# A change to a kernel

A Trainium2 kernel in Tile. Each change is traced through the code before it is run; then its result is given, and at the end why.

## The inputs

The reference program's inputs, by name, type and shape:

~~~text
x: float32 [2708, 256]
adj: float32 [2708, 2708]
L0_gnn_gat_W: float32 [3, 256, 256]
L0_gnn_gat_a: float32 [3, 512, 1]
L0_gnn_edge_Wih: float32 [768, 256]
L0_gnn_edge_Whh: float32 [768, 256]
L0_gnn_edge_bih: float32 [768]
L0_gnn_edge_bhh: float32 [768]
L0_gnn_node_Wih: float32 [768, 256]
L0_gnn_node_Whh: float32 [768, 256]
L0_gnn_node_bih: float32 [768]
L0_gnn_node_bhh: float32 [768]
L1_gnn_W: float32 [256, 256]
L1_gnn_a_src: float32 [4, 64]
L1_gnn_a_dst: float32 [4, 64]
L1_gnn_bias: float32 [256]
~~~

## The kernel

This version passes the check below.

~~~python
from contextlib import ExitStack
import concourse.bass as bass
import concourse.tile as tile
from concourse import mybir
from concourse.masks import make_identity
from concourse._compat import with_exitstack
F32 = mybir.dt.float32
AF = mybir.ActivationFunctionType
ALU = mybir.AluOpType
AX = mybir.AxisListType
PSUM = bass.MemoryType.PSUM
DRAM = bass.MemoryType.DRAM
P = 128
D = 256
KD = D // P
HEADS0 = 3
HEADS1 = 4
C1 = D // HEADS1
SLOPE = 0.2
NEG0 = -9.0e15
NEG1 = -1.0e30
EPS = 1e-5
CH = 512
@with_exitstack
def tile_adj_resnorm(ctx: ExitStack, tc: tile.TileContext, i: dict, out: bass.AP):
    nc = tc.nc
    x, xT_in, adj, adjT = i["x"], i["xT"], i["adj"], i["adjT"]
    N = x.shape[0]
    NB = (N + P - 1) // P
    NF = N // P
    size = [min(P, N - b * P) for b in range(NB)]
    chunks = [(c, min(CH, N - c)) for c in range(0, N, CH)]
    groups = [list(range(g, min(g + 4, NB))) for g in range(0, NB, 4)]
    def cols(b):
        return slice(b * P, b * P + size[b])
    const = ctx.enter_context(tc.tile_pool(name="const", bufs=1))
    apool = ctx.enter_context(tc.tile_pool(name="adj", bufs=2))
    dram = ctx.enter_context(tc.tile_pool(name="spill", bufs=1, space=DRAM))
    def load_adj(src, b):
        t = apool.tile([P, N], F32, name="arow")
        nc.sync.dma_start(t[: size[b]], src[b * P : b * P + size[b], :])
        return t
    ident = const.tile([P, P], F32, name="ident")
    make_identity(nc, ident)
    off_diag = const.tile([P, P], F32, name="off_diag")
    nc.vector.tensor_scalar(off_diag, ident, -1.0, 1.0, op0=ALU.mult, op1=ALU.add)
    eps = const.tile([P, 1], F32, name="eps")
    nc.vector.memset(eps, EPS)
    diag = const.tile([P, NB], F32, name="diag")
    xn = const.tile([P, NB, D], F32, name="xn")
    nc.scalar.dma_start(xn[:, :NF, :], x[: NF * P, :].rearrange("(b p) d -> p b d", p=P))
    if NF < NB:
        nc.scalar.dma_start(xn[: size[NF], NF, :], x[NF * P :, :])
    sa_dram = dram.tile([P, KD, N], F32, name="sa_dram")
    es_dram = dram.tile([P, KD, N], F32, name="es_dram")
    def load_kd(pool, src, width, name):
        t = pool.tile([P, KD, width], F32, name=name)
        nc.scalar.dma_start(t, src.rearrange("(k p) n -> p k n", p=P))
        return t
    def row_bcast(pool, src, width, name):
        t = pool.tile([P, width], F32, name=name)
        nc.scalar.dma_start(t, bass.AP(tensor=src.tensor, offset=src.offset, ap=[[0, P], [1, width]]))
        return t
    def transposed_into(psum_pool, sb_pool, src, p, g):
        pt = psum_pool.tile([P, 4, P], F32, name="pt")
        for s, b in enumerate(g):
            nc.tensor.transpose(pt[: size[b], s, :p], src[:p, cols(b)], ident[:p, :p])
        qt = sb_pool.tile([P, 4, P], F32, name="qt")
        full = sum(size[b] == P for b in g)
        if full:
            nc.scalar.copy(qt[:, :full, :p], pt[:, :full, :p])
        for s in range(full, len(g)):
            nc.scalar.copy(qt[: size[g[s]], s, :p], pt[: size[g[s]], s, :p])
        return qt
    with tc.tile_pool(name="l0", bufs=1) as l0:
        e_b = l0.tile([P, 2 * HEADS0, N], F32, name="e_b")
        gat_w = l0.tile([P, HEADS0, KD, D], F32, name="gat_w")
        nc.scalar.dma_start(gat_w, i["L0_gnn_gat_W"].rearrange("h (k p) e -> p h k e", p=P))
        with tc.tile_pool(name="e", bufs=1) as ep, tc.tile_pool(name="e_mask", bufs=2) as mp, tc.tile_pool(
            name="e_ps", bufs=1, space=PSUM
        ) as eps_ps, tc.tile_pool(name="e_ps2", bufs=2, space=PSUM) as ps2:
            xT = load_kd(ep, xT_in, N, "xT")
            a_b = row_bcast(ep, i["L0_gnn_gat_a"], HEADS0 * 2 * D, "a_b")
            uw = ep.tile([P, KD, 3 * HEADS0], F32, name="uw")
            junk = ep.tile([P, D], F32, name="junk")
            for h in range(HEADS0):
                for part in range(2):
                    for k in range(KD):
                        c = part * HEADS0 + h
                        a0 = (2 * h + part) * D
                        nc.vector.scalar_tensor_tensor(
                            junk, gat_w[:, h, k, :], 1.0, a_b[:, a0 : a0 + D],
                            op0=ALU.mult, op1=ALU.mult, accum_out=uw[:, k, c : c + 1],
                        )
            nc.vector.tensor_copy(uw[:, :, 2 * HEADS0 :], uw[:, :, :HEADS0])
            u = ep.tile([P, NB, 3 * HEADS0], F32, name="u")
            for b in range(NB):
                p = size[b]
                pu = ps2.tile([P, 512], F32, name="pe")
                for k in range(KD):
                    nc.tensor.matmul(
                        pu[:p, : 3 * HEADS0], lhsT=xT[:, k, cols(b)], rhs=uw[:, k, :],
                        start=(k == 0), stop=(k == KD - 1),
                    )
                nc.scalar.copy(u[:p, b, :], pu[:p, : 3 * HEADS0])
            ne = 2 * HEADS0
            pe = eps_ps.tile([P, len(chunks), CH], F32, name="pe_acc")
            for b in range(NB):
                p = size[b]
                at = load_adj(adjT, b)
                nc.vector.tensor_mul(at[:p, cols(b)], at[:p, cols(b)], off_diag[:p, :p])
                for sign, op in enumerate((ALU.is_gt, ALU.is_lt)):
                    m = mp.tile([P, N], F32, name=f"m{sign}")
                    nc.vector.tensor_scalar(m[:p], at[:p], 0.0, None, op0=op)
                    for n, (c0, w) in enumerate(chunks):
                        nc.tensor.matmul(
                            pe[:ne, n, :w],
                            lhsT=u[:p, b, sign * HEADS0 : sign * HEADS0 + ne],
                            rhs=m[:p, c0 : c0 + w],
                            start=(b == 0 and sign == 0), stop=(b == NB - 1 and sign == 1),
                        )
            e = ep.tile([ne, N], F32, name="e")
            for n, (c0, w) in enumerate(chunks):
                nc.scalar.copy(e[:, c0 : c0 + w], pe[:ne, n, :w])
                nc.vector.scalar_tensor_tensor(
                    e[:, c0 : c0 + w], e[:, c0 : c0 + w], SLOPE, e[:, c0 : c0 + w],
                    op0=ALU.mult, op1=ALU.max,
                )
                for k in range(ne):
                    pb = ps2.tile([P, 512], F32, name="pe")
                    nc.tensor.matmul(
                        pb[:, :w], lhsT=ident[:ne, k : k + 1].to_broadcast([ne, P]),
                        rhs=e[:, c0 : c0 + w], start=True, stop=True,
                    )
                    eng = nc.scalar.copy if k % 2 else nc.vector.tensor_copy
                    eng(e_b[:, k, c0 : c0 + w], pb[:, :w])
        with tc.tile_pool(name="a_mask", bufs=1) as mp, tc.tile_pool(name="a_q", bufs=3) as qp, tc.tile_pool(
            name="a_qt", bufs=3
        ) as tp, tc.tile_pool(name="a_small", bufs=2) as sp, tc.tile_pool(
            name="a_pt", bufs=3, space=PSUM
        ) as ps_t, tc.tile_pool(name="a_pz", bufs=2, space=PSUM) as ps_z, tc.tile_pool(
            name="a_po", bufs=1, space=PSUM
        ) as ps_o:
            def aggregated(src, p):
                pz = ps_z.tile([P, D], F32, name="pz")
                for g in groups:
                    qt = transposed_into(ps_t, tp, src, p, g)
                    for s, b in enumerate(g):
                        nc.tensor.matmul(
                            pz[:p, :], lhsT=qt[: size[b], s, :p], rhs=xn[: size[b], b, :],
                            start=(b == 0), stop=(b == NB - 1),
                        )
                return pz
            for b in range(NB):
                p = size[b]
                a = load_adj(adj, b)
                dj = sp.tile([P, P], F32, name="dj")
                nc.vector.scalar_tensor_tensor(
                    dj[:p, :p], a[:p, cols(b)], 1.0, ident[:p, :p],
                    op0=ALU.mult, op1=ALU.mult, accum_out=diag[:p, b : b + 1],
                )
                nc.vector.tensor_mul(a[:p, cols(b)], a[:p, cols(b)], off_diag[:p, :p])
                not_pos = mp.tile([P, N], F32, name="not_pos")
                nc.vector.tensor_scalar(not_pos[:p], a[:p], 0.0, NEG0, op0=ALU.is_le, op1=ALU.mult)
                not_neg = mp.tile([P, N], F32, name="not_neg")
                nc.vector.tensor_scalar(not_neg[:p], a[:p], 0.0, NEG0, op0=ALU.is_ge, op1=ALU.mult)
                z = sp.tile([P, 1 + HEADS0, D], F32, name="z", bufs=1)
                pz = aggregated(a, p)
                nc.vector.tensor_copy(z[:p, 0, :], pz[:p, :])
                for h in range(HEADS0):
                    q = qp.tile([P, N], F32, name="q")
                    qm = qp.tile([P, N], F32, name="qm", bufs=1)
                    nc.vector.tensor_add(q[:p], not_pos[:p], e_b[:p, h, :])
                    nc.gpsimd.tensor_add(qm[:p], not_neg[:p], e_b[:p, HEADS0 + h, :])
                    nc.vector.tensor_max(q[:p], q[:p], qm[:p])
                    nmax = sp.tile([P, 1], F32, name="nmax")
                    nc.vector.tensor_reduce(nmax[:p], q[:p], AX.X, ALU.max, negate=True)
                    den = sp.tile([P, 1], F32, name="den")
                    nc.scalar.activation(q[:p], q[:p], AF.Exp, bias=nmax[:p], accum_out=den[:p])
                    rden = sp.tile([P, 1], F32, name="rden")
                    nc.vector.reciprocal(rden[:p], den[:p])
                    nc.vector.tensor_mul(q[:p], q[:p], a[:p])
                    pz = aggregated(q, p)
                    nc.vector.tensor_scalar(z[:p, 1 + h, :], pz[:p, :], rden[:p], None, op0=ALU.mult)
                zT = sp.tile([P, 1 + HEADS0, KD, P], F32, name="zT", bufs=1)
                for half in range(2):
                    pt = ps_o.tile([P, 2, KD, P], F32, name="pzt")
                    for s in range(2):
                        for k in range(KD):
                            nc.tensor.transpose(
                                pt[:, s, k, :p], z[:p, 2 * half + s, k * P : (k + 1) * P], ident[:p, :p]
                            )
                    nc.scalar.copy(zT[:, 2 * half : 2 * half + 2, :, :p], pt[:, :, :, :p])
                nc.sync.dma_start(sa_dram[:, :, cols(b)], zT[:, 0, :, :p])
                po = ps_o.tile([P, KD, P], F32, name="po")
                for o in range(KD):
                    for n in range(HEADS0 * KD):
                        h, k = divmod(n, KD)
                        nc.tensor.matmul(
                            po[:, o, :p], lhsT=gat_w[:, h, k, o * P : (o + 1) * P], rhs=zT[:, 1 + h, k, :p],
                            start=(n == 0), stop=(n == HEADS0 * KD - 1),
                        )
                es = sp.tile([P, KD, P], F32, name="es")
                nc.scalar.mul(es[:, :, :p], po[:, :, :p], 1.0 / HEADS0)
                nc.sync.dma_start(es_dram[:, :, cols(b)], es[:, :, :p])
    l1 = ctx.enter_context(tc.tile_pool(name="l1", bufs=1))
    src_b = l1.tile([P, HEADS1, N], F32, name="src_b")
    hh = l1.tile([P, NB, D], F32, name="hh")
    dst = l1.tile([P, NB, HEADS1], F32, name="dst")
    bias_b = row_bcast(l1, i["L1_gnn_bias"], D, "bias_b")
    mv = l1.tile([P, NB, 2], F32, name="mv")
    rstd = l1.tile([P, NB], F32, name="rstd")
    nc.gpsimd.memset(mv, 1.0)
    def stats(pool, y, p, b):
        st = pool.tile([P, nc.vector.BN_STATS_DIM], F32, name="st")
        nc.vector.bn_stats(st[:p], y)
        nc.vector.bn_aggr(mv[:p, b, :], st[:p])
    def rstds(g):
        s = slice(g[0], g[-1] + 1)
        nc.scalar.activation(rstd[:, s], mv[:, s, 1], AF.Sqrt, bias=eps)
        nc.vector.reciprocal(rstd[:, s], rstd[:, s])
    def normed(y, b):
        p = size[b]
        nc.vector.tensor_scalar(
            y, y, mv[:p, b, 0:1], rstd[:p, b : b + 1], op0=ALU.subtract, op1=ALU.mult
        )
    with tc.tile_pool(name="gru", bufs=1) as gp, tc.tile_pool(name="gru_w", bufs=2) as wp, tc.tile_pool(
        name="gru_ps", bufs=6, space=PSUM
    ) as ps, tc.tile_pool(name="gru_pt", bufs=2, space=PSUM) as ps_t:
        xT = load_kd(gp, xT_in, N, "xT1")
        cells = []
        for cell in ("edge", "node"):
            w_i = load_kd(gp, i[f"L0_gnn_{cell}_WihT"], 3 * D, f"{cell}_wi")
            w_h = load_kd(gp, i[f"L0_gnn_{cell}_WhhT"], 3 * D, f"{cell}_wh")
            b_i = gp.tile([P, 3 * KD], F32, name=f"{cell}_bi")
            b_h = gp.tile([P, 3 * KD], F32, name=f"{cell}_bh")
            nc.scalar.dma_start(b_i, i[f"L0_gnn_{cell}_bihT"])
            nc.scalar.dma_start(b_h, i[f"L0_gnn_{cell}_bhhT"])
            b_s = gp.tile([P, 3 * KD], F32, name=f"{cell}_bs")
            nc.vector.tensor_add(b_s, b_i, b_h)
            cells.append((w_i, w_h, b_i, b_h, b_s))
        w1 = gp.tile([P, KD, D + HEADS1], F32, name="w1")
        nc.scalar.dma_start(w1[:, :, :D], i["L1_gnn_W"].rearrange("(k p) n -> p k n", p=P))
        as_b = row_bcast(gp, i["L1_gnn_a_src"], D, "as_b")
        ad_b = row_bcast(gp, i["L1_gnn_a_dst"], D, "ad_b")
        w_src = gp.tile([P, KD, HEADS1], F32, name="w_src")
        for k in range(KD):
            for vec, to in ((as_b, w_src[:, k, :]), (ad_b, w1[:, k, D:])):
                t = wp.tile([P, D], F32, name="wa")
                nc.vector.tensor_mul(t, w1[:, k, :D], vec)
                nc.vector.tensor_reduce(to, t.rearrange("p (h c) -> p h c", h=HEADS1), AX.X, ALU.add)
        for c, (c0, w) in enumerate(chunks):
            cc = slice(c0, c0 + w)
            blocks = [b for b in range(NB) if c0 <= b * P < c0 + w]
            sup = []
            for name, src in (("sa", sa_dram), ("es", es_dram)):
                t = wp.tile([P, KD, CH], F32, name=name)
                nc.sync.dma_start(t[:, :, :w], src[:, :, cc])
                sup.append(t)
            total = wp.tile([P, KD, CH], F32, name="total")
            for n, (w_i, w_h, b_i, b_h, b_s) in enumerate(cells):
                for o in range(KD):
                    def product(gate, terms):
                        pg = ps.tile([P, CH], F32, name="pg")
                        r0 = gate * D + o * P
                        todo = [(wt, v, k) for wt, v in terms for k in range(KD)]
                        for m, (wt, v, k) in enumerate(todo):
                            nc.tensor.matmul(
                                pg[:, :w], lhsT=wt[:, k, r0 : r0 + P], rhs=v[:, k, :],
                                start=(m == 0), stop=(m == len(todo) - 1),
                            )
                        return pg[:, :w]
                    def bias(t, gate):
                        return t[:, gate * KD + o : gate * KD + o + 1]
                    of_s, of_x = (w_i, sup[n][:, :, :w]), (w_h, xT[:, :, cc])
                    pr = product(0, (of_s, of_x))
                    pz = product(1, (of_s, of_x))
                    ph = product(2, (of_x,))
                    pn = product(2, (of_s,))
                    r = wp.tile([P, CH], F32, name="r")[:, :w]
                    z = wp.tile([P, CH], F32, name="z")[:, :w]
                    t = wp.tile([P, CH], F32, name="t")[:, :w]
                    nc.scalar.activation(r, pr, AF.Sigmoid, bias=bias(b_s, 0))
                    nc.scalar.activation(z, pz, AF.Sigmoid, bias=bias(b_s, 1))
                    nc.vector.scalar_tensor_tensor(t, ph, bias(b_h, 2), r, op0=ALU.add, op1=ALU.mult)
                    nc.vector.tensor_add(t, t, pn)
                    nc.scalar.activation(t, t, AF.Tanh, bias=bias(b_i, 2))
                    nc.gpsimd.tensor_sub(r, xT[:, o, cc], t)
                    nc.vector.tensor_mul(r, r, z)
                    if n == 0:
                        nc.vector.tensor_add(total[:, o, :w], r, t)
                    else:
                        nc.vector.tensor_add(r, r, t)
                        nc.vector.tensor_add(total[:, o, :w], total[:, o, :w], r)
            for b in blocks:
                p = size[b]
                pt = ps_t.tile([P, CH], F32, name="ptr")
                for o in range(KD):
                    nc.tensor.transpose(
                        pt[:p, o * P : (o + 1) * P], total[:, o, b * P - c0 : b * P - c0 + p], ident
                    )
                y = xn[:p, b, :]
                nc.vector.scalar_tensor_tensor(y, pt[:p, :D], diag[:p, b : b + 1], y, op0=ALU.mult, op1=ALU.add)
                stats(wp, y, p, b)
            rstds(blocks)
            for b in blocks:
                p = size[b]
                y = xn[:p, b, :]
                normed(y, b)
                pt = ps_t.tile([P, CH], F32, name="ptr")
                for o in range(KD):
                    nc.tensor.transpose(pt[:, o * P : o * P + p], y[:, o * P : (o + 1) * P], ident[:p, :p])
                nc.scalar.copy(
                    xT[:, :, cols(b)], pt[:, : KD * P].rearrange("q (o j) -> q o j", o=KD)[:, :, :p]
                )
                ph = ps_t.tile([P, CH], F32, name="ptr")
                for k in range(KD):
                    nc.tensor.matmul(
                        ph[:p, : D + HEADS1], lhsT=xT[:, k, cols(b)], rhs=w1[:, k, :],
                        start=(k == 0), stop=(k == KD - 1),
                    )
                nc.scalar.copy(hh[:p, b, :], ph[:p, :D])
                nc.vector.tensor_copy(dst[:p, b, :], ph[:p, D : D + HEADS1])
            for h in range(HEADS1):
                pb = ps.tile([P, CH], F32, name="pg")
                for k in range(KD):
                    nc.tensor.matmul(
                        pb[:, :w], lhsT=w_src[:, k, h : h + 1].to_broadcast([P, P]), rhs=xT[:, k, cc],
                        start=(k == 0), stop=(k == KD - 1),
                    )
                nc.scalar.copy(src_b[:, h, cc], pb[:, :w])
    with tc.tile_pool(name="b_mask", bufs=1) as mp, tc.tile_pool(name="b_q", bufs=4) as qp, tc.tile_pool(
        name="b_qt", bufs=3
    ) as tp, tc.tile_pool(name="b_small", bufs=4) as sp, tc.tile_pool(
        name="b_pt", bufs=4, space=PSUM
    ) as ps_t, tc.tile_pool(name="b_po", bufs=2, space=PSUM) as ps_o:
        for g in groups:
            for b in g:
                p = size[b]
                at = load_adj(adjT, b)
                off = mp.tile([P, N], F32, name="off")
                nc.vector.tensor_scalar(off[:p], at[:p], 0.5, NEG1, op0=ALU.is_le, op1=ALU.mult)
                po = ps_o.tile([P, HEADS1, C1], F32, name="po")
                den = sp.tile([P, HEADS1], F32, name="den1")
                for h in range(HEADS1):
                    q = qp.tile([P, N], F32, name="q1")
                    nc.vector.scalar_tensor_tensor(
                        q[:p], src_b[:p, h, :], dst[:p, b, h : h + 1], off[:p], op0=ALU.add, op1=ALU.add
                    )
                    nmax = sp.tile([P, 1], F32, name="nmax1")
                    nc.vector.tensor_reduce(nmax[:p], q[:p], AX.X, ALU.max, negate=True)
                    nc.vector.scalar_tensor_tensor(q[:p], q[:p], SLOPE, q[:p], op0=ALU.mult, op1=ALU.max)
                    nml = sp.tile([P, 1], F32, name="nml")
                    nc.vector.scalar_tensor_tensor(
                        nml[:p], nmax[:p], SLOPE, nmax[:p], op0=ALU.mult, op1=ALU.min
                    )
                    nc.scalar.activation(q[:p], q[:p], AF.Exp, bias=nml[:p], accum_out=den[:p, h : h + 1])
                    for gi in groups:
                        qt = transposed_into(ps_t, tp, q, p, gi)
                        for s, bi in enumerate(gi):
                            nc.tensor.matmul(
                                po[:p, h, :], lhsT=qt[: size[bi], s, :p],
                                rhs=hh[: size[bi], bi, h * C1 : (h + 1) * C1],
                                start=(bi == 0), stop=(bi == NB - 1),
                            )
                nc.vector.reciprocal(den[:p], den[:p])
                y = sp.tile([P, HEADS1, C1], F32, name="y")
                nc.vector.tensor_mul(
                    y[:p], po[:p], den[:p].rearrange("p (h o) -> p h o", o=1).to_broadcast([p, HEADS1, C1])
                )
                y2 = y[:p].rearrange("p h c -> p (h c)")
                nc.vector.tensor_add(y2, y2, bias_b[:p])
                nc.vector.tensor_add(xn[:p, b, :], xn[:p, b, :], y2)
                stats(sp, xn[:p, b, :], p, b)
            rstds(g)
            for b in g:
                p = size[b]
                normed(xn[:p, b, :], b)
                nc.sync.dma_start(out[b * P : b * P + p, :], xn[:p, b, :])
_OUT = ((2708, 256), "float32")
def _laid_out(inputs):
    import numpy as np
    given = {k: np.asarray(v) for k, v in inputs.items()}
    arrays = {k: given[k] for k in ("x", "adj", "L0_gnn_gat_W", "L0_gnn_gat_a")}
    arrays |= {k: v for k, v in given.items() if k.startswith("L1_")}
    arrays["xT"] = given["x"].T
    arrays["adjT"] = given["adj"].T
    for cell in ("edge", "node"):
        for w in ("Wih", "Whh"):
            arrays[f"L0_gnn_{cell}_{w}T"] = given[f"L0_gnn_{cell}_{w}"].T
        for b in ("bih", "bhh"):
            arrays[f"L0_gnn_{cell}_{b}T"] = given[f"L0_gnn_{cell}_{b}"].reshape(-1, P).T
    return {k: np.ascontiguousarray(v) for k, v in arrays.items()}
def kernel(**inputs):
    import numpy as _np
    import concourse.bacc as _bacc
    from concourse.bass_utils import run_bass_kernel_spmd as _run
    nc = _bacc.Bacc("TRN2", target_bir_lowering=False, num_devices=1)
    arrays, args = {}, {}
    for name, a in _laid_out(inputs).items():
        arrays[f"in_{name}_dram"] = a
        args[name] = nc.dram_tensor(f"in_{name}_dram", a.shape, mybir.dt.from_np(a.dtype), kind="ExternalInput").ap()
    out = nc.dram_tensor("out_0_dram", _OUT[0], mybir.dt.from_np(_np.dtype(_OUT[1])), kind="ExternalOutput").ap()
    with tile.TileContext(nc) as tc:
        tile_adj_resnorm(tc, args, out)
    r = _run(nc, [arrays], core_ids=[0])
    return r.results[0]["out_0_dram"]
~~~

## The check

Each version is built for the chip and then run in the instruction-level simulator with its race detector on. The run must end, and the outputs must be finite and agree with the reference within bounds. A version can fail by a data race, a semaphore race, a deadlock, NaN or inf, wrong values, a read of memory that it has not written, or a refusal by the build. The simulator fills memory that was never written with NaN and refuses most reads of bytes that still belong to an earlier tile. Tile gives a tile its slot at its first write; tiles of one tag take their slots in the order in which the code first writes them, while other ready work may be reordered; a deadlock over slots is found when the kernel is built.

## Change 1, to the kernel above

~~~diff
--- before.py
+++ after.py
@@ -5,6 +5,7 @@
 from concourse.masks import make_identity
 from concourse._compat import with_exitstack
 F32 = mybir.dt.float32
+BF16 = mybir.dt.bfloat16
 AF = mybir.ActivationFunctionType
 ALU = mybir.AluOpType
 AX = mybir.AxisListType
@@ -21,8 +22,514 @@
 NEG1 = -1.0e30
 EPS = 1e-5
 CH = 512
+SHIFT0 = 25.0
+REACH0 = 75.0
+REACH1 = 30.0
 @with_exitstack
-def tile_adj_resnorm(ctx: ExitStack, tc: tile.TileContext, i: dict, out: bass.AP):
+def fast_path(ctx: ExitStack, tc: tile.TileContext, i: dict, out: bass.AP, bad: bass.AP):
+    nc = tc.nc
+    x, xT_in, adj, adjT = i["x"], i["xT"], i["adj"], i["adjT"]
+    N = x.shape[0]
+    NB = (N + P - 1) // P
+    NF = N // P
+    size = [min(P, N - b * P) for b in range(NB)]
+    chunks = [(c, min(CH, N - c)) for c in range(0, N, CH)]
+    NC = len(chunks)
+    def blocks_of(c):
+        c0, w = chunks[c]
+        return [b for b in range(NB) if c0 <= b * P < c0 + w]
+    const = ctx.enter_context(tc.tile_pool(name="f_const", bufs=1))
+    tiles = ctx.enter_context(tc.tile_pool(name="f_adj", bufs=8))
+    ps = ctx.enter_context(tc.tile_pool(name="f_ps", bufs=6, space=PSUM))
+    aux = ctx.enter_context(tc.tile_pool(name="f_aux", bufs=2, space=PSUM))
+    def bank():
+        return ps.tile([P, CH], F32, name="acc")
+    def side():
+        return aux.tile([P, CH], F32, name="side")
+    ident = const.tile([P, P], F32, name="f_ident")
+    make_identity(nc, ident)
+    off_diag = const.tile([P, P], F32, name="f_off_diag")
+    nc.vector.tensor_scalar(off_diag, ident, -1.0, 1.0, op0=ALU.mult, op1=ALU.add)
+    eps = const.tile([P, 1], F32, name="f_eps")
+    nc.vector.memset(eps, EPS)
+    shift = const.tile([P, 1], F32, name="f_shift")
+    nc.vector.memset(shift, -SHIFT0)
+    diag = const.tile([P, NB], F32, name="f_diag")
+    low = const.tile([P, NC * NB], F32, name="f_low")
+    nc.gpsimd.memset(low, 0.0)
+    def load_kd(pool, src, width, name):
+        t = pool.tile([P, KD, width], F32, name=name)
+        nc.scalar.dma_start(t, src.rearrange("(k p) n -> p k n", p=P))
+        return t
+    def row_bcast(pool, src, width, name):
+        t = pool.tile([P, width], F32, name=name)
+        nc.scalar.dma_start(t, bass.AP(tensor=src.tensor, offset=src.offset, ap=[[0, P], [1, width]]))
+        return t
+    def load_tile(src, b, c):
+        c0, w = chunks[c]
+        t = tiles.tile([P, CH], F32, name="at")
+        nc.sync.dma_start(t[: size[b], :w], src[b * P : b * P + size[b], c0 : c0 + w])
+        return t
+    def without_diag(t, b, c):
+        if b in blocks_of(c):
+            p, o = size[b], b * P - chunks[c][0]
+            nc.vector.tensor_mul(t[:p, o : o + p], t[:p, o : o + p], off_diag[:p, :p])
+    def split3(pool, pieces, v, p, name):
+        n = v.shape[-1]
+        rest = pool.tile([P, n], F32, name=name)
+        nc.vector.tensor_copy(pieces[:p, 0, :], v)
+        nc.vector.tensor_sub(rest[:p], v, pieces[:p, 0, :])
+        nc.vector.tensor_copy(pieces[:p, 1, :], rest[:p])
+        nc.vector.tensor_sub(rest[:p], rest[:p], pieces[:p, 1, :])
+        nc.vector.tensor_copy(pieces[:p, 2, :], rest[:p])
+    sx = const.tile([P, NC, KD * CH], F32, name="f_sx")
+    def saT(o, c):
+        return sx[:, c, o * CH : o * CH + chunks[c][1]]
+    def xn1(b):
+        c, n = divmod(b, CH // P)
+        return sx[: size[b], c, n * D : (n + 1) * D]
+    xT = const.tile([P, KD, N], F32, name="f_xT")
+    E = const.tile([P, NB, HEADS0], F32, name="f_E")
+    E3 = const.tile([P, NB, 3, HEADS0], BF16, name="f_E3")
+    sum3 = const.tile([3 * HEADS0, HEADS0], F32, name="f_sum3")
+    small = ctx.enter_context(tc.tile_pool(name="f_small", bufs=2))
+    wts = ctx.enter_context(tc.tile_pool(name="f_wts", bufs=1))
+    l1 = ctx.enter_context(tc.tile_pool(name="f_l1", bufs=1))
+    ah = l1.tile([P, NB, D], F32, name="f_ah")
+    A = l1.tile([P, NB, HEADS1], F32, name="f_A")
+    r1 = l1.tile([P, NB, HEADS1], F32, name="f_r1")
+    s_d = l1.tile([P, NB, 2 * HEADS1], F32, name="f_s_d")
+    nc.gpsimd.memset(s_d, 0.0)
+    mv = l1.tile([P, NB, 2], F32, name="f_mv")
+    rstd = l1.tile([P, NB], F32, name="f_rstd")
+    nc.gpsimd.memset(mv, 1.0)
+    xsum = l1.tile([P, KD, NC], F32, name="f_xsum")
+    mid_stack = ctx.enter_context(ExitStack())
+    mid = mid_stack.enter_context(tc.tile_pool(name="f_mid", bufs=1))
+    xn = mid.tile([P, NB, D], F32, name="f_xn")
+    gat_w = mid.tile([P, HEADS0, KD, D], F32, name="f_gat_w")
+    a_stack = ctx.enter_context(ExitStack())
+    ap = a_stack.enter_context(tc.tile_pool(name="f_a", bufs=1))
+    u3 = ap.tile([P, NB, 3, HEADS0], BF16, name="f_u3")
+    e_col = ap.tile([P, NB, HEADS0], F32, name="f_e_col")
+    nc.gpsimd.memset(e_col, 0.0)
+    nc.vector.tensor_add(sum3, ident[: 3 * HEADS0, 0:3], ident[: 3 * HEADS0, 3:6])
+    nc.vector.tensor_add(sum3, sum3, ident[: 3 * HEADS0, 6:9])
+    nc.scalar.dma_start(gat_w, i["L0_gnn_gat_W"].rearrange("h (k p) e -> p h k e", p=P))
+    a_b = row_bcast(ap, i["L0_gnn_gat_a"], HEADS0 * 2 * D, "f_a_b")
+    for b0 in range(0, NF, 7):
+        nc.scalar.dma_start(
+            xn[:, b0 : b0 + 7, :], x[b0 * P : (b0 + 7) * P, :].rearrange("(b p) d -> p b d", p=P)
+        )
+    if NF < NB:
+        nc.scalar.dma_start(xn[: size[NF], NF, :], x[NF * P :, :])
+    nc.scalar.dma_start(xT, xT_in.rearrange("(k p) n -> p k n", p=P))
+    cells = []
+    for cell in ("edge", "node"):
+        w_i = load_kd(mid, i[f"L0_gnn_{cell}_WihT"], 3 * D, f"f_{cell}_wi")
+        w_h = load_kd(mid, i[f"L0_gnn_{cell}_WhhT"], 3 * D, f"f_{cell}_wh")
+        b_i = mid.tile([P, 3 * KD], F32, name=f"f_{cell}_bi")
+        b_h = mid.tile([P, 3 * KD], F32, name=f"f_{cell}_bh")
+        nc.scalar.dma_start(b_i, i[f"L0_gnn_{cell}_bihT"])
+        nc.scalar.dma_start(b_h, i[f"L0_gnn_{cell}_bhhT"])
+        b_s = mid.tile([P, 3 * KD], F32, name=f"f_{cell}_bs")
+        nc.vector.tensor_add(b_s, b_i, b_h)
+        cells.append((w_i, w_h, b_i, b_h, b_s))
+    w1 = wts.tile([P, KD, D + 2 * HEADS1], F32, name="f_w1")
+    nc.scalar.dma_start(w1[:, :, :D], i["L1_gnn_W"].rearrange("(k p) n -> p k n", p=P))
+    as_b = row_bcast(ap, i["L1_gnn_a_src"], D, "f_as_b")
+    ad_b = row_bcast(ap, i["L1_gnn_a_dst"], D, "f_ad_b")
+    bias_b = row_bcast(wts, i["L1_gnn_bias"], D, "f_bias_b")
+    for k in range(KD):
+        for vec, c in ((as_b, D), (ad_b, D + HEADS1)):
+            t = ap.tile([P, D], F32, name="f_wa")
+            nc.vector.tensor_mul(t, w1[:, k, :D], vec)
+            nc.vector.tensor_reduce(
+                w1[:, k, c : c + HEADS1], t.rearrange("p (h c) -> p h c", h=HEADS1), AX.X, ALU.add
+            )
+    uw = ap.tile([P, KD, HEADS0], F32, name="f_uw")
+    junk = ap.tile([P, D], F32, name="f_junk")
+    for h in range(HEADS0):
+        for k in range(KD):
+            nc.vector.scalar_tensor_tensor(
+                junk, gat_w[:, h, k, :], 1.0, a_b[:, 2 * h * D : (2 * h + 1) * D],
+                op0=ALU.mult, op1=ALU.mult, accum_out=uw[:, k, h : h + 1],
+            )
+    for c, (c0, w) in enumerate(chunks):
+        pz = [bank() for _ in range(KD)]
+        masks = []
+        for b in range(NB):
+            p = size[b]
+            at = load_tile(adjT, b, c)
+            if b in blocks_of(c):
+                o = b * P - c0
+                dj = small.tile([P, P], F32, name="dj")
+                nc.vector.scalar_tensor_tensor(
+                    dj[:p, :p], at[:p, o : o + p], 1.0, ident[:p, :p],
+                    op0=ALU.mult, op1=ALU.mult, accum_out=diag[:p, b : b + 1],
+                )
+            without_diag(at, b, c)
+            masks.append(ap.tile([P, CH], BF16, name="mask", bufs=30))
+            nc.vector.tensor_scalar(masks[b][:p, :w], at[:p, :w], 0.0, None, op0=ALU.is_gt)
+            nc.vector.tensor_reduce(low[:p, c * NB + b : c * NB + b + 1], at[:p, :w], AX.X, ALU.min)
+            for o in range(KD):
+                nc.tensor.matmul(
+                    pz[o][:, :w], lhsT=xn[:p, b, o * P : (o + 1) * P], rhs=at[:p, :w],
+                    start=(b == 0), stop=(b == NB - 1),
+                )
+        for o in range(KD):
+            nc.scalar.copy(saT(o, c), pz[o][:, :w])
+        if c == 0:
+            for b in range(NB):
+                p = size[b]
+                pu = side()
+                for k in range(KD):
+                    nc.tensor.matmul(
+                        pu[:p, :HEADS0], lhsT=xT[:, k, b * P : b * P + p], rhs=uw[:, k, :],
+                        start=(k == 0), stop=(k == KD - 1),
+                    )
+                u = small.tile([P, HEADS0], F32, name="u")
+                nc.scalar.copy(u[:p], pu[:p, :HEADS0])
+                split3(small, u3[:, b, :, :], u[:p], p, "u_rest")
+        pe = bank()
+        for b in range(NB):
+            p = size[b]
+            nc.tensor.matmul(
+                pe[: 3 * HEADS0, :w], lhsT=u3[:p, b, :, :].rearrange("p s h -> p (s h)"),
+                rhs=masks[b][:p, :w], start=(b == 0), stop=(b == NB - 1),
+            )
+        e9 = small.tile([P, CH], F32, name="rows", bufs=4)
+        nc.scalar.copy(e9[: 3 * HEADS0, :w], pe[: 3 * HEADS0, :w])
+        bl = blocks_of(c)
+        pc = side()
+        for n, b in enumerate(bl):
+            p, o = size[b], b * P - c0
+            nc.tensor.matmul(
+                pc[:p, n * HEADS0 : (n + 1) * HEADS0], lhsT=e9[: 3 * HEADS0, o : o + p], rhs=sum3,
+                start=True, stop=True,
+            )
+        for n, b in enumerate(bl):
+            p = size[b]
+            nc.vector.tensor_copy(e_col[:p, b, :], pc[:p, n * HEADS0 : (n + 1) * HEADS0])
+    nc.vector.scalar_tensor_tensor(e_col, e_col, SLOPE, e_col, op0=ALU.mult, op1=ALU.max)
+    nc.vector.tensor_scalar(
+        E, e_col, SHIFT0 + REACH0, SHIFT0 - REACH0, op0=ALU.min, op1=ALU.max
+    )
+    nc.scalar.activation(E, E, AF.Exp, bias=shift)
+    for b in range(NB):
+        split3(small, E3[:, b, :, :], E[: size[b], b, :], size[b], "E_rest")
+    worst = const.tile([P, 5], F32, name="f_worst")
+    ef = e_col.rearrange("p b h -> p (b h)")
+    nc.vector.tensor_reduce(worst[:, 0:1], low, AX.X, ALU.min, negate=True)
+    nc.vector.tensor_reduce(worst[:, 1:2], ef, AX.X, ALU.max)
+    nc.vector.tensor_scalar(worst[:, 1:2], worst[:, 1:2], -(SHIFT0 + REACH0), None, op0=ALU.add)
+    nc.vector.tensor_reduce(worst[:, 2:3], ef, AX.X, ALU.min, negate=True)
+    nc.vector.tensor_scalar(worst[:, 2:3], worst[:, 2:3], SHIFT0 - REACH0, None, op0=ALU.add)
+    a_stack.close()
+    def stats(y, p, b):
+        st = small.tile([P, nc.vector.BN_STATS_DIM], F32, name="st")
+        nc.vector.bn_stats(st[:p], y)
+        nc.vector.bn_aggr(mv[:p, b, :], st[:p])
+    def rstds(g):
+        s = slice(g[0], g[-1] + 1)
+        nc.scalar.activation(rstd[:, s], mv[:, s, 1], AF.Sqrt, bias=eps)
+        nc.vector.reciprocal(rstd[:, s], rstd[:, s])
+    def normed(y, b):
+        p = size[b]
+        nc.vector.tensor_scalar(
+            y, y, mv[:p, b, 0:1], rstd[:p, b : b + 1], op0=ALU.subtract, op1=ALU.mult
+        )
+    b_stack = ctx.enter_context(ExitStack())
+    scaled_pool = b_stack.enter_context(tc.tile_pool(name="f_scaled", bufs=2))
+    zp = b_stack.enter_context(tc.tile_pool(name="f_z", bufs=2))
+    gp = b_stack.enter_context(tc.tile_pool(name="f_gru", bufs=2))
+    def heads(c):
+        c0, w = chunks[c]
+        acc = [[bank() for _ in range(KD)] for _ in range(HEADS0)]
+        pd = side()
+        for b in range(NB):
+            p = size[b]
+            at = load_tile(adjT, b, c)
+            without_diag(at, b, c)
+            sc = []
+            for h in range(HEADS0):
+                s = scaled_pool.tile([P, CH], F32, name=f"ae{h}")
+                nc.vector.tensor_scalar(s[:p, :w], at[:p, :w], E[:p, b, h : h + 1], None, op0=ALU.mult)
+                sc.append(s)
+            m = scaled_pool.tile([P, CH], BF16, name="m")
+            nc.vector.tensor_scalar(m[:p, :w], at[:p, :w], 0.0, None, op0=ALU.is_gt)
+            for o in range(KD):
+                for h in range(HEADS0):
+                    nc.tensor.matmul(
+                        acc[h][o][:, :w], lhsT=xn[:p, b, o * P : (o + 1) * P], rhs=sc[h][:p, :w],
+                        start=(b == 0), stop=(b == NB - 1),
+                    )
+            nc.tensor.matmul(
+                pd[: 3 * HEADS0, :w], lhsT=E3[:p, b, :, :].rearrange("p s h -> p (s h)"), rhs=m[:p, :w],
+                start=(b == 0), stop=(b == NB - 1),
+            )
+        d9 = small.tile([P, CH], F32, name="rows", bufs=4)
+        nc.scalar.copy(d9[: 3 * HEADS0, :w], pd[: 3 * HEADS0, :w])
+        return acc, d9
+    def divided(c, acc, d9):
+        w = chunks[c][1]
+        pd = side()
+        nc.tensor.matmul(pd[:HEADS0, :w], lhsT=sum3, rhs=d9[: 3 * HEADS0, :w], start=True, stop=True)
+        rden = small.tile([P, CH], F32, name="rows", bufs=4)
+        nc.vector.tensor_scalar(rden[:HEADS0, :w], pd[:HEADS0, :w], 0.0, None, op0=ALU.is_equal)
+        nc.vector.tensor_add(rden[:HEADS0, :w], rden[:HEADS0, :w], pd[:HEADS0, :w])
+        nc.vector.reciprocal(rden[:HEADS0, :w], rden[:HEADS0, :w])
+        z = zp.tile([P, HEADS0, KD, CH], F32, name="z", bufs=1)
+        for h in range(HEADS0):
+            pb = side()
+            nc.tensor.matmul(
+                pb[:, :w], lhsT=ident[:HEADS0, h : h + 1].to_broadcast([HEADS0, P]),
+                rhs=rden[:HEADS0, :w], start=True, stop=True,
+            )
+            rb = zp.tile([P, CH], F32, name="rb")
+            nc.scalar.mul(rb[:, :w], pb[:, :w], 1.0 / HEADS0)
+            for o in range(KD):
+                nc.vector.tensor_mul(z[:, h, o, :w], acc[h][o][:, :w], rb[:, :w])
+        return z
+    def cells_and_norm(c, z):
+        c0, w = chunks[c]
+        cc = slice(c0, c0 + w)
+        es = gp.tile([P, KD, CH], F32, name="es", bufs=1)
+        for o in range(KD):
+            po = side()
+            for n in range(HEADS0 * KD):
+                h, k = divmod(n, KD)
+                nc.tensor.matmul(
+                    po[:, :w], lhsT=gat_w[:, h, k, o * P : (o + 1) * P], rhs=z[:, h, k, :w],
+                    start=(n == 0), stop=(n == HEADS0 * KD - 1),
+                )
+            nc.scalar.copy(es[:, o, :w], po[:, :w])
+        total = gp.tile([P, KD, CH], F32, name="total", bufs=1)
+        sup = ([saT(o, c) for o in range(KD)], [es[:, o, :w] for o in range(KD)])
+        of_xT = [xT[:, o, cc] for o in range(KD)]
+        for n, (w_i, w_h, b_i, b_h, b_s) in enumerate(cells):
+            for o in range(KD):
+                def product(gate, terms):
+                    pg = side()
+                    r0 = gate * D + o * P
+                    todo = [(wt, v, k) for wt, v in terms for k in range(KD)]
+                    for m, (wt, v, k) in enumerate(todo):
+                        nc.tensor.matmul(
+                            pg[:, :w], lhsT=wt[:, k, r0 : r0 + P], rhs=v[k],
+                            start=(m == 0), stop=(m == len(todo) - 1),
+                        )
+                    return pg[:, :w]
+                def bias(t, gate):
+                    return t[:, gate * KD + o : gate * KD + o + 1]
+                of_s, of_x = (w_i, sup[n]), (w_h, of_xT)
+                r = gp.tile([P, CH], F32, name="r")[:, :w]
+                zt = gp.tile([P, CH], F32, name="zt")[:, :w]
+                t = gp.tile([P, CH], F32, name="t")[:, :w]
+                pr = product(0, (of_x, of_s))
+                nc.scalar.activation(r, pr, AF.Sigmoid, bias=bias(b_s, 0))
+                pz = product(1, (of_x, of_s))
+                nc.scalar.activation(zt, pz, AF.Sigmoid, bias=bias(b_s, 1))
+                ph = product(2, (of_x,))
+                nc.vector.scalar_tensor_tensor(t, ph, bias(b_h, 2), r, op0=ALU.add, op1=ALU.mult)
+                pn = product(2, (of_s,))
+                nc.vector.tensor_add(t, t, pn)
+                nc.scalar.activation(t, t, AF.Tanh, bias=bias(b_i, 2))
+                nc.gpsimd.tensor_sub(r, xT[:, o, cc], t)
+                nc.gpsimd.tensor_mul(r, r, zt)
+                if n == 0:
+                    nc.gpsimd.tensor_add(total[:, o, :w], r, t)
+                else:
+                    nc.gpsimd.tensor_add(r, r, t)
+                    nc.gpsimd.tensor_add(total[:, o, :w], total[:, o, :w], r)
+        bl = blocks_of(c)
+        for b in bl:
+            p = size[b]
+            pt = side()
+            for o in range(KD):
+                nc.tensor.transpose(
+                    pt[:p, o * P : (o + 1) * P], total[:, o, b * P - c0 : b * P - c0 + p], ident
+                )
+            y = xn1(b)
+            nc.vector.scalar_tensor_tensor(
+                y, pt[:p, :D], diag[:p, b : b + 1], xn[:p, b, :], op0=ALU.mult, op1=ALU.add
+            )
+            stats(y, p, b)
+        rstds(bl)
+        for b in bl:
+            p = size[b]
+            y = xn1(b)
+            normed(y, b)
+            pt = side()
+            for o in range(KD):
+                nc.tensor.transpose(pt[:, o * P : o * P + p], y[:, o * P : (o + 1) * P], ident[:p, :p])
+            nc.scalar.copy(
+                xT[:, :, b * P : b * P + p], pt[:, : KD * P].rearrange("q (o j) -> q o j", o=KD)[:, :, :p]
+            )
+        nc.vector.tensor_reduce(xsum[:, :, c], xT[:, :, cc], AX.X, ALU.add)
+    def projections(c):
+        c0, w = chunks[c]
+        bl = blocks_of(c)
+        for b in bl:
+            p = size[b]
+            ph = side()
+            for k in range(KD):
+                nc.tensor.matmul(
+                    ph[:p, : D + 2 * HEADS1], lhsT=xT[:, k, b * P : b * P + p], rhs=w1[:, k, :],
+                    start=(k == 0), stop=(k == KD - 1),
+                )
+            nc.scalar.copy(ah[:p, b, :], ph[:p, :D])
+            nc.vector.tensor_copy(s_d[:p, b, :], ph[:p, D : D + 2 * HEADS1])
+        bs = slice(bl[0], bl[-1] + 1)
+        nc.vector.tensor_scalar(
+            r1[:, bs, :], s_d[:, bs, :HEADS1], REACH1, -REACH1, op0=ALU.min, op1=ALU.max
+        )
+        nc.scalar.activation(A[:, bs, :], r1[:, bs, :], AF.Exp)
+        nc.scalar.activation(r1[:, bs, :], r1[:, bs, :], AF.Exp, scale=SLOPE - 1.0)
+        for b in bl:
+            p = size[b]
+            v = ah[:p, b, :].rearrange("p (h c) -> p h c", h=HEADS1)
+            nc.gpsimd.tensor_mul(
+                v, v, A[:p, b, :].rearrange("p (h o) -> p h o", o=1).to_broadcast([p, HEADS1, C1])
+            )
+    before = None
+    for c in range(NC):
+        acc, d9 = heads(c)
+        z = divided(c, acc, d9)
+        if before is not None:
+            cells_and_norm(*before)
+            projections(before[0])
+        before = (c, z)
+    cells_and_norm(*before)
+    projections(before[0])
+    b_stack.close()
+    mid_stack.close()
+    sf = s_d.rearrange("p b h -> p (b h)")
+    nc.vector.tensor_reduce(worst[:, 3:4], sf, AX.X, ALU.max)
+    nc.vector.tensor_reduce(worst[:, 4:5], sf, AX.X, ALU.min, negate=True)
+    nc.vector.tensor_scalar(worst[:, 3:5], worst[:, 3:5], -REACH1, None, op0=ALU.add)
+    nc.vector.tensor_reduce(bad, worst, AX.X, ALU.max)
+    mp = ctx.enter_context(tc.tile_pool(name="f_m1", bufs=3))
+    qp = ctx.enter_context(tc.tile_pool(name="f_q", bufs=3))
+    sbp = ctx.enter_context(tc.tile_pool(name="f_S", bufs=2))
+    op = ctx.enter_context(tc.tile_pool(name="f_o", bufs=2))
+    xmean = l1.tile([P, KD], F32, name="f_xmean")
+    nc.vector.tensor_reduce(xmean, xsum, AX.X, ALU.add)
+    nc.vector.tensor_scalar(xmean, xmean, 1.0 / N, None, op0=ALU.mult)
+    hmean = l1.tile([P, D], F32, name="f_hmean")
+    pm = side()
+    for k in range(KD):
+        nc.tensor.matmul(
+            pm[:, :D], lhsT=xmean[:, k : k + 1].to_broadcast([P, P]), rhs=w1[:, k, :D],
+            start=(k == 0), stop=(k == KD - 1),
+        )
+    nc.scalar.copy(hmean, pm[:, :D])
+    def on_all_partitions(c):
+        c0, w = chunks[c]
+        pd = side()
+        for k in range(KD):
+            nc.tensor.matmul(
+                pd[:HEADS1, :w], lhsT=w1[:, k, D + HEADS1 :], rhs=xT[:, k, c0 : c0 + w],
+                start=(k == 0), stop=(k == KD - 1),
+            )
+        S = small.tile([P, CH], F32, name="rows", bufs=4)
+        nc.vector.tensor_scalar(
+            S[:HEADS1, :w], pd[:HEADS1, :w], REACH1, -REACH1, op0=ALU.min, op1=ALU.max
+        )
+        nc.scalar.activation(S[:HEADS1, :w], S[:HEADS1, :w], AF.Exp, scale=1.0 - SLOPE)
+        S_b = sbp.tile([P, HEADS1, CH], F32, name="S_b")
+        for h in range(HEADS1):
+            pb = side()
+            nc.tensor.matmul(
+                pb[:, :w], lhsT=ident[:HEADS1, h : h + 1].to_broadcast([HEADS1, P]), rhs=S[:HEADS1, :w],
+                start=True, stop=True,
+            )
+            nc.scalar.copy(S_b[:, h, :w], pb[:, :w])
+        return S_b
+    def attended(c, S_b):
+        w = chunks[c][1]
+        po = [bank() for _ in range(HEADS1 // 2)]
+        pd = bank()
+        for b in range(NB):
+            p = size[b]
+            at = load_tile(adj, b, c)
+            m = mp.tile([P, CH], F32, name="m1")
+            nc.vector.tensor_scalar(m[:p, :w], at[:p, :w], 0.5, None, op0=ALU.is_gt)
+            for h in range(HEADS1):
+                q = qp.tile([P, CH], F32, name=f"q{h}")
+                nc.vector.scalar_tensor_tensor(
+                    q[:p, :w], S_b[:p, h, :w], r1[:p, b, h : h + 1], m[:p, :w], op0=ALU.max, op1=ALU.mult
+                )
+                half = slice(C1 * (h % 2), C1 * (h % 2 + 1))
+                nc.tensor.matmul(
+                    po[h // 2][half, :w], lhsT=ah[:p, b, h * C1 : (h + 1) * C1], rhs=q[:p, :w],
+                    start=(b == 0), stop=(b == NB - 1), skip_group_check=True,
+                )
+                nc.tensor.matmul(
+                    pd[32 * h : 32 * (h + 1), :w], lhsT=A[:p, b, h : h + 1].to_broadcast([p, 32]),
+                    rhs=q[:p, :w], start=(b == 0), stop=(b == NB - 1), skip_group_check=True,
+                )
+        o = op.tile([P, 3, CH], F32, name="o")
+        for n, t in enumerate((*po, pd)):
+            nc.scalar.copy(o[:, n, :w], t[:, :w])
+        return o
+    def finished(c, o):
+        c0 = chunks[c][0]
+        bl = blocks_of(c)
+        for b in bl:
+            p, at = size[b], b * P - c0
+            pt = side()
+            for n in range(3):
+                nc.tensor.transpose(pt[:p, n * P : (n + 1) * P], o[:, n, at : at + p], ident)
+            den = small.tile([P, HEADS1], F32, name="den")
+            nc.vector.tensor_copy(
+                den[:p], pt[:p, D : D + P].rearrange("p (h r) -> p h r", h=HEADS1)[:, :, 0]
+            )
+            none = small.tile([P, HEADS1], F32, name="none")
+            nc.vector.tensor_scalar(none[:p], den[:p], 0.0, None, op0=ALU.is_equal)
+            nc.vector.tensor_add(den[:p], den[:p], none[:p])
+            nc.vector.reciprocal(den[:p], den[:p])
+            y = small.tile([P, HEADS1, C1], F32, name="y")
+            nc.vector.tensor_mul(
+                y[:p], pt[:p, :D].rearrange("p (h c) -> p h c", h=HEADS1),
+                den[:p].rearrange("p (h o) -> p h o", o=1).to_broadcast([p, HEADS1, C1]),
+            )
+            y2 = y[:p].rearrange("p h c -> p (h c)")
+            nc.vector.scalar_tensor_tensor(
+                y2, hmean[:p], none[:p, 0:1], y2, op0=ALU.mult, op1=ALU.add
+            )
+            nc.gpsimd.tensor_add(y2, y2, bias_b[:p])
+            nc.gpsimd.tensor_add(xn1(b), xn1(b), y2)
+            stats(xn1(b), p, b)
+        rstds(bl)
+        for b in bl:
+            normed(xn1(b), b)
+            nc.sync.dma_start(out[b * P : b * P + size[b], :], xn1(b))
+    S_b, before = on_all_partitions(0), None
+    for c in range(NC):
+        S_next = on_all_partitions(c + 1) if c + 1 < NC else None
+        o = attended(c, S_b)
+        if before is not None:
+            finished(*before)
+        S_b, before = S_next, (c, o)
+    finished(*before)
+def tile_adj_resnorm(tc: tile.TileContext, i: dict, out: bass.AP):
+    nc = tc.nc
+    with tc.tile_pool(name="guard", bufs=1) as gp:
+        bad = gp.tile([P, 1], F32, name="bad")
+        fast_path(tc, i, out, bad)
+        with tc.tile_pool(name="guard_ps", bufs=1, space=PSUM) as ps:
+            one = gp.tile([P, 1], F32, name="guard_ones")
+            nc.vector.memset(one, 1.0)
+            nc.vector.tensor_scalar(bad, bad, 0.0, None, op0=ALU.is_gt)
+            n = ps.tile([1, 1], F32, name="n_bad")
+            nc.tensor.matmul(n, lhsT=bad, rhs=one, start=True, stop=True)
+            flag = gp.tile([1, 1], mybir.dt.int32, name="flag")
+            nc.vector.tensor_copy(flag, n)
+        taken = nc.values_load(flag[0:1, 0:1], min_val=0, max_val=P)
+        with tc.If(taken > 0):
+            general_path(tc, i, out)
+@with_exitstack
+def general_path(ctx: ExitStack, tc: tile.TileContext, i: dict, out: bass.AP):
     nc = tc.nc
     x, xT_in, adj, adjT = i["x"], i["xT"], i["adj"], i["adjT"]
     N = x.shape[0]
@@ -177,7 +684,7 @@
                     nc.vector.tensor_reduce(nmax[:p], q[:p], AX.X, ALU.max, negate=True)
                     den = sp.tile([P, 1], F32, name="den")
                     nc.scalar.activation(q[:p], q[:p], AF.Exp, bias=nmax[:p], accum_out=den[:p])
-                    rden = sp.tile([P, 1], F32, name="rden")
+                    rden = sp.tile([P, 1], F32, name="rows", bufs=4)
                     nc.vector.reciprocal(rden[:p], den[:p])
                     nc.vector.tensor_mul(q[:p], q[:p], a[:p])
                     pz = aggregated(q, p)
~~~

### Trace

1. Inventory.
 - Hunk 1 adds `BF16`.
 - Hunk 2 adds SHIFT0, REACH0, REACH1 and `fast_path`. PSUM tags are `acc` (6) and `side` (2). SBUF pools are f_const, f_adj (8), f_small, f_wts, f_l1, f_mid, then f_a, later replaced by f_scaled/f_z/f_gru, then f_m1/f_q/f_S/f_o.
 - The same hunk adds a wrapper holding `bad`, `flag` and a `tc.If`, and renames the old body `general_path`.
 - Hunk 3 renames tag `rden` to `rows` with bufs=4 in the general path.

2. Sizes: N=2708 gives NB=22, NF=21, last block 20 rows, NC=6, last chunk w=148. `range(0, NF, 7)` gives 0, 7, 14, so blocks 0..20 are loaded, and block 21 separately.

3. SBUF bytes per partition, padded to 32.
 - f_const: 512+512+32+32+96+544+24576+21664+288+416+32+32 = 48736.
 - f_adj: 16384.
 - f_small: dj 1024, rows 8192, y 2048, six small tags 384 = 11648.
 - f_wts: 3136.
 - f_l1: 22528+352+352+704+192+96+64+32+1024 = 25344.
 - f_mid: xn 22528, gat_w 6144, four weights 24576, biases 192 = 53440.
 - guard: 96. The sum is 158784.
 - f_a: masks 30720, a_b 6144, as_b/ad_b 2048, wa 1024, junk 1024, rest 736 = 41696, for 200480.
 - Second phase: scaled 14336, f_z 12288+4096, f_gru 4096+4096+12288 = 51200, for 209984.
 - The Trainium skill's SBUF page leaves 224−16 = 208 KiB, 212992 bytes. Margin is 3008, tight but inside.
 - The general path's largest phase is near 202.5 KB, and the guard and `rows` add only 160.

4. PSUM: 6+2 = 8 banks. `fast_path`'s stack closes before `guard_ps` opens one, and `guard_ps` closes before the If, so the general path again has eight.

5. Is `z` with bufs=1 a deadlock? Loop c=1 runs `heads(1)`, `divided(1)`, and only then `cells_and_norm(0, z0)`, which reads z0.
 - z1's first write waits for the `po` matmuls of cells(0), later in the code.
 - In divided(1), pb0 and pb1 are drained into the two `rb` slots. pb2 is written, but its copy waits for an rb slot whose reader is the blocked z1 multiply. That holds one `side` bank.
 - cells(0) then takes `side` tiles in code order with the other bank: po(o=0) is copied to `es`, freeing it, then po(o=1). No `acc` bank is needed; acc(1) stays full.
 - After po(o=1) z0 is released and z1 proceeds. The reordering of ready work permits this, and same-tag order is kept, so no cycle forms. Later trips are alike, and the last cells call has no successor.

6. Could the other rings jam? `mask` has 30 slots and 22 per chunk; chunk 1's ninth mask waits for chunk 0's first `pe` matmul, which depends only on u3, from earlier code. Phase A holds two pz and one pe of six. `heads` takes six after these drain. In the last phase `attended` takes three. `S_b` has two slots, and S_b(2) follows attended(0). `o` has two, with finished(0) before o(2). Beside e9 in phase A and S in the last phase, `rows` holds d9 and rden of two chunks at most. None jams.

7. Alias in `sx`: `saT(o,c)` and `xn1(b)` share chunk c. For c=0, xn1(0) covers columns 0..255, over saT(0). The saT reads are the cells' products, all traced before `y = xn1(b)` is written, and y reads the separate `xn`. Last chunk: xn1(20), xn1(21) cover 0..511. Access tracking orders these.

8. Never-written bytes: `e_col`, `s_d`, `low` and `mv` are memset before whole-tile reads, covering rows 20..127 of block 21. E is computed from full e_col; E3 and u3 are read only to `size[b]`. `sum3` adds ident columns 0:3, 3:6, 6:9, forming the sum of three pieces. All five `worst` columns are written before `bad`. Partial transposes write 20 columns per half, and the copy reads `[:, :, :p]`.

9. Layer 0 arithmetic: for nonnegative adj, old e_h sums u_src over positive entries; the new one uses `is_gt` masks with three bf16 pieces. Both matmul operands are bf16. Softmax becomes a·E over ΣE; the shift cancels. An empty row gives z=0 either way, through `is_equal` plus one. Range: exp(±75), about 4e32, times 2708 stays below 3e38. Negative entries off the diagonal or e outside [−50,100] make `worst` positive.

10. Layer 1: exp(lrelu(s+d)) = e^s·e^{0.2d}·max(e^{0.8d}, e^{−0.8s}). `A` is e^s, `r1` gets scale −0.8, `S` gets 0.8, and e^{0.2d} cancels. adj[j,i] equals adjT[i,j], so the loads match. A column without edges gives den 0, and `none` adds `hmean`, the uniform average of the old softmax. The clamps at ±30 trigger the guard when exceeded.

11. Do the four `pd` groups erase each other? Outputs are partitions 32h..32h+31, one quadrant each; `po` halves are quadrants 0–1 and 2–3. The Trainium skill's PSUM page says a first matmul clears the bank only in the quadrants it writes. Each start at b=0 thus touches its own group. These are column tiles, which may share a bank. All 128 partitions are written before `nc.scalar.copy(o...)`.

12. Operand rules: gpsimd calls touch only es/r/zt/total, ah, y2 and xn1, all SBUF. Vector instructions have one PSUM tensor: rden+pd, acc×rb, pt×den. Outputs stay within 512 columns (264 for `ph`). bf16 is never written to PSUM.

13. Wrapper: `n` is 1×1, a count of 0..128, exactly converted to int32; `max_val=P` covers it. The general path rewrites `out` after the fast stores, and both are traced stores to the same DRAM. How `values_load` builds is not printed.

14. Hunk 3: [P,1] tiles under `rows` in `a_small`, where no other tile has that tag; harmless.

15. Forecast: no fault was found. The riskiest new access is z1's write while z0 waits to be read; it closes because `nc.scalar.copy(es[:, o, :w], po[:, :w])` needs only the free `side` bank. The 3008-byte margin and the If are the remaining risks. The version should pass.

Verdict before the run: it passes the check (chance of passing: 77 in 100).

### Result

The version passed the check. It also gave the right result on a Trainium2 chip.

## Why change 1 passed

A near version was refused by the build:

~~~text
ValueError: Not enough space for pool "f_a" with 54.71875 kb per partition, max_allocated=0 in MemoryType.SB. There was 44.28125 kb per partition left
  Pool allocated at kernel.py:112
  line 901, in kernel: tile_adj_resnorm(tc, args, out)
  line 506, in tile_adj_resnorm: with tc.tile_pool(name="guard", bufs=1) as gp:
~~~

From that version to this one (the hunks that bear on the fault; 5 others are left out):

~~~diff
--- before.py
+++ after.py
@@ -55,10 +55,7 @@
     shift = const.tile([P, 1], F32, name="f_shift")
     nc.vector.memset(shift, -SHIFT0)
-    ones = const.tile([P, P], F32, name="f_ones")
-    nc.vector.memset(ones, 1.0)
     diag = const.tile([P, NB], F32, name="f_diag")
     low = const.tile([P, NC * NB], F32, name="f_low")
     nc.gpsimd.memset(low, 0.0)
-    xn = const.tile([P, NB, D], F32, name="f_xn")
     def load_kd(pool, src, width, name):
         t = pool.tile([P, KD, width], F32, name=name)
@@ -96,5 +93,4 @@
     E3 = const.tile([P, NB, 3, HEADS0], BF16, name="f_E3")
     sum3 = const.tile([3 * HEADS0, HEADS0], F32, name="f_sum3")
-    gat_w = const.tile([P, HEADS0, KD, D], F32, name="f_gat_w")
     small = ctx.enter_context(tc.tile_pool(name="f_small", bufs=2))
     wts = ctx.enter_context(tc.tile_pool(name="f_wts", bufs=1))
@@ -109,4 +105,8 @@
     nc.gpsimd.memset(mv, 1.0)
     xsum = l1.tile([P, KD, NC], F32, name="f_xsum")
+    mid_stack = ctx.enter_context(ExitStack())
+    mid = mid_stack.enter_context(tc.tile_pool(name="f_mid", bufs=1))
+    xn = mid.tile([P, NB, D], F32, name="f_xn")
+    gat_w = mid.tile([P, HEADS0, KD, D], F32, name="f_gat_w")
     a_stack = ctx.enter_context(ExitStack())
     ap = a_stack.enter_context(tc.tile_pool(name="f_a", bufs=1))
@@ -127,11 +127,11 @@
     cells = []
     for cell in ("edge", "node"):
-        w_i = load_kd(wts, i[f"L0_gnn_{cell}_WihT"], 3 * D, f"f_{cell}_wi")
-        w_h = load_kd(wts, i[f"L0_gnn_{cell}_WhhT"], 3 * D, f"f_{cell}_wh")
-        b_i = wts.tile([P, 3 * KD], F32, name=f"f_{cell}_bi")
-        b_h = wts.tile([P, 3 * KD], F32, name=f"f_{cell}_bh")
+        w_i = load_kd(mid, i[f"L0_gnn_{cell}_WihT"], 3 * D, f"f_{cell}_wi")
+        w_h = load_kd(mid, i[f"L0_gnn_{cell}_WhhT"], 3 * D, f"f_{cell}_wh")
+        b_i = mid.tile([P, 3 * KD], F32, name=f"f_{cell}_bi")
+        b_h = mid.tile([P, 3 * KD], F32, name=f"f_{cell}_bh")
         nc.scalar.dma_start(b_i, i[f"L0_gnn_{cell}_bihT"])
         nc.scalar.dma_start(b_h, i[f"L0_gnn_{cell}_bhhT"])
-        b_s = wts.tile([P, 3 * KD], F32, name=f"f_{cell}_bs")
+        b_s = mid.tile([P, 3 * KD], F32, name=f"f_{cell}_bs")
         nc.vector.tensor_add(b_s, b_i, b_h)
         cells.append((w_i, w_h, b_i, b_h, b_s))
@@ -158,5 +158,5 @@
     for c, (c0, w) in enumerate(chunks):
         pz = [bank() for _ in range(KD)]
-        masks = ap.tile([P, NB, CH], BF16, name="masks", bufs=2)
+        masks = []
         for b in range(NB):
             p = size[b]
@@ -170,5 +170,6 @@
                 )
             without_diag(at, b, c)
-            nc.vector.tensor_scalar(masks[:p, b, :w], at[:p, :w], 0.0, None, op0=ALU.is_gt)
+            masks.append(ap.tile([P, CH], BF16, name="mask", bufs=30))
+            nc.vector.tensor_scalar(masks[b][:p, :w], at[:p, :w], 0.0, None, op0=ALU.is_gt)
             nc.vector.tensor_reduce(low[:p, c * NB + b : c * NB + b + 1], at[:p, :w], AX.X, ALU.min)
             for o in range(KD):
@@ -196,8 +197,8 @@
             nc.tensor.matmul(
                 pe[: 3 * HEADS0, :w], lhsT=u3[:p, b, :, :].rearrange("p s h -> p (s h)"),
-                rhs=masks[:p, b, :w], start=(b == 0), stop=(b == NB - 1),
-            )
-        e9 = small.tile([3 * HEADS0, CH], F32, name="e9")
-        nc.scalar.copy(e9[:, :w], pe[: 3 * HEADS0, :w])
+                rhs=masks[b][:p, :w], start=(b == 0), stop=(b == NB - 1),
+            )
+        e9 = small.tile([P, CH], F32, name="rows", bufs=4)
+        nc.scalar.copy(e9[: 3 * HEADS0, :w], pe[: 3 * HEADS0, :w])
         bl = blocks_of(c)
         pc = side()
@@ -265,15 +269,15 @@
                 start=(b == 0), stop=(b == NB - 1),
             )
-        d9 = small.tile([3 * HEADS0, CH], F32, name="d9")
-        nc.scalar.copy(d9[:, :w], pd[: 3 * HEADS0, :w])
+        d9 = small.tile([P, CH], F32, name="rows", bufs=4)
+        nc.scalar.copy(d9[: 3 * HEADS0, :w], pd[: 3 * HEADS0, :w])
         return acc, d9
     def divided(c, acc, d9):
         w = chunks[c][1]
         pd = side()
-        nc.tensor.matmul(pd[:HEADS0, :w], lhsT=sum3, rhs=d9[:, :w], start=True, stop=True)
-        rden = small.tile([HEADS0, CH], F32, name="rden")
-        nc.vector.tensor_scalar(rden[:, :w], pd[:HEADS0, :w], 0.0, None, op0=ALU.is_equal)
-        nc.vector.tensor_add(rden[:, :w], rden[:, :w], pd[:HEADS0, :w])
-        nc.vector.reciprocal(rden[:, :w], rden[:, :w])
+        nc.tensor.matmul(pd[:HEADS0, :w], lhsT=sum3, rhs=d9[: 3 * HEADS0, :w], start=True, stop=True)
+        rden = small.tile([P, CH], F32, name="rows", bufs=4)
+        nc.vector.tensor_scalar(rden[:HEADS0, :w], pd[:HEADS0, :w], 0.0, None, op0=ALU.is_equal)
+        nc.vector.tensor_add(rden[:HEADS0, :w], rden[:HEADS0, :w], pd[:HEADS0, :w])
+        nc.vector.reciprocal(rden[:HEADS0, :w], rden[:HEADS0, :w])
         z = zp.tile([P, HEADS0, KD, CH], F32, name="z", bufs=1)
         for h in range(HEADS0):
@@ -396,4 +403,5 @@
     projections(before[0])
     b_stack.close()
+    mid_stack.close()
     sf = s_d.rearrange("p b h -> p (b h)")
     nc.vector.tensor_reduce(worst[:, 3:4], sf, AX.X, ALU.max)
@@ -424,11 +432,14 @@
                 start=(k == 0), stop=(k == KD - 1),
             )
-        S = small.tile([HEADS1, CH], F32, name="S")
-        nc.scalar.activation(S[:, :w], pd[:HEADS1, :w], AF.Exp, scale=1.0 - SLOPE)
+        S = small.tile([P, CH], F32, name="rows", bufs=4)
+        nc.vector.tensor_scalar(
+            S[:HEADS1, :w], pd[:HEADS1, :w], REACH1, -REACH1, op0=ALU.min, op1=ALU.max
+        )
+        nc.scalar.activation(S[:HEADS1, :w], S[:HEADS1, :w], AF.Exp, scale=1.0 - SLOPE)
         S_b = sbp.tile([P, HEADS1, CH], F32, name="S_b")
         for h in range(HEADS1):
             pb = side()
             nc.tensor.matmul(
-                pb[:, :w], lhsT=ident[:HEADS1, h : h + 1].to_broadcast([HEADS1, P]), rhs=S[:, :w],
+                pb[:, :w], lhsT=ident[:HEADS1, h : h + 1].to_broadcast([HEADS1, P]), rhs=S[:HEADS1, :w],
                 start=True, stop=True,
             )
~~~

The resource that the message reports short is SBUF; a smaller mask ring, shared `rows` slots and pools closed early keep it in bounds. By padded sums, 158784 bytes are held before `f_a`. The 30-slot `mask` ring brings `f_a` to 41696 bytes. The near version's `masks = ap.tile([P, NB, CH], BF16, name="masks", bufs=2)` took 45056 bytes instead of 30720. That makes 56032, exactly the message's 54.71875 kb, against 45344 left.

The ring alone would not suffice. `f_scaled`, `f_z` and `f_gru` need 51200. Dropping `ones` frees 512, and sharing `rows` among e9, d9, rden and S frees 8192, so 54048 are left and 2848 spare. In the last phase `f_m1`, `f_q`, `f_S` and `f_o` need 59392. They fit because `mid_stack.close()` returns 53440 bytes of `xn`, `gat_w` and GRU weights, none of them read afterwards.

The rule that a pool must fit in what is left comes from the message. The near version stopped at `f_a`; the later two shortages are computed, not run. The smaller ring is also safe in order: chunk 1's ninth mask waits for chunk 0's first `pe` matmul, whose inputs come from earlier code.

The trace in hindsight. The forecast was right. Step 3 decided it: its 41696 for `f_a` equals the message's figure less 14336 bytes. Its "Margin is 3008" is about 2848, since the message's 45344 left plus 167488 computed for the near version gives 212832, not 212992; the 160 bytes are unexplained. It did not sum the last phase (59392).

Step 6, "depends only on u3": that matmul also reads `masks[0]`. Step 12, "gpsimd calls touch only es/r/zt/total": gpsimd never touches `es`, and also touches `t`, `xT`, `A`, `bias_b` and the memset tiles, all SBUF.

The result settles the slot order of `z` and the building of `values_load` and the If, which step 13 left open. Whether the fallback branch ran is not shown.

To carry over. When a second path with long-lived tiles is put before a kernel, add up padded SBUF bytes for every phase between pool closes, and check that each pool closed early holds nothing read later.
